# A change to a kernel

A Trainium2 kernel in raw Bass. Each change is traced through the code before it is run; then its result is given, and at the end why.

## The inputs

The reference program's inputs, by name, type and shape:

~~~text
x: float32 [4, 256, 256]
ctx_2048: float32 [4, 256, 256]
L0_ffn_router_weight: float32 [16, 256]
L0_ffn_router_bias: float32 [16]
L0_ffn_gate_up_proj: float32 [16, 256, 512]
L0_ffn_gate_up_proj_bias: float32 [16, 512]
L0_ffn_down_proj: float32 [16, 256, 256]
L0_ffn_down_proj_bias: float32 [16, 256]
~~~

## The kernel

This version passes the check below. Parts that the changes do not touch are left out, as marked.

~~~python
import math
from contextlib import ExitStack
import concourse.bass as bass
from concourse import mybir
F32 = mybir.dt.float32
F32R = mybir.dt.float32r
BF16 = mybir.dt.bfloat16
F16 = mybir.dt.float16
U32 = mybir.dt.uint32
I32 = mybir.dt.int32
ALU = mybir.AluOpType
ACT = mybir.ActivationFunctionType
AX = mybir.AxisListType
P = 128
# ... lines 15 to 18 left out
TOP_K = 4
WARM_UP = 36
def xattn_moe(nc, x, ctx_in, w_router, b_router, w_gu, b_gu, w_dn, b_dn, score_dram, out):
    B, S, D = x.shape
    E = w_router.shape[0]
    H = 16
    HD = D // H
    PAIRS = H // 2
    T = B * S
    NT = T // P
    TB = S // P
    KD = D // P
    F = w_dn.shape[1]
    FD = F // P
    SC = 1.0 / HD ** 0.5
    ST = 64
    UNITS = 6
    W = KD * 2 * F + FD * D
    NB = T * TOP_K // P + E - 1
    NB_PAD = NB + NB % 2
    XG = 6
    ST_RING, P_RING = 4, 12
    assert (B, TB, KD, FD, E, P * 8) == (4, 2, 2, 2, 16, T)
    y_dram = nc.dram_tensor("y_rows", (T + P, D + E), F32, kind="Internal").ap()
    acc = [nc.dram_tensor(f"acc_rows{j}", (T + P, D), F32, kind="Internal").ap() for j in range(2)]
    with ExitStack() as es:
        def sb(name, shape, dt=F32):
            return es.enter_context(nc.sbuf_tensor(name, shape, dt))
        def sem(name):
            return es.enter_context(nc.semaphore(name))
        ps = es.enter_context(nc.psum_tensor("ps", [P, 8, 512], F32))
        SCORE, WORK, PVB = (0, 1, 2, 3), (4, 5, 6), 7
        ident = sb("ident", [P, P])
# ... lines 52 to 54 left out
        tok_id = sb("tok_id", [P, NT])
        pad_id = sb("pad_id", [P, 1])
        row_i = sb("row_i", [P, 1], I32)
        row_e = sb("row_e", [P, 1], I32)
        row_j = sb("row_j", [P, 1], I32)
        row_0 = sb("row_0", [P, 1])
        row_f = sb("row_f", [P, 1])
        row_thr = sb("row_thr", [P, 1])
        expert_of = sb("expert_of", [P, P], F32R)
        before_b = sb("before_b", [P, P], BF16)
        ones_b = sb("ones_b", [P, P], BF16)
# ... lines 66 to 79 stand in the diff
        y = y_ext[:, :, 0:D]
        stats = sb("stats", [P, NT, 6])
        mv = sb("mv", [P, NT, 2])
        neg_half = sb("neg_half", [P, TB])
        var_eps = sb("var_eps", [P, 2, NT])
        rstd = sb("rstd", [P, 2, NT])
        q_norm = sb("q_norm", [P, 2, TB, D])
        q_t = sb("q_t", [P, 2, PAIRS, S], F32R)
        k_t = sb("k_t", [P, 2, PAIRS, S], F32R)
        v_aug = sb("v_aug", [P, 2, TB, H, 32])
        neg_max = sb("neg_max", [P, 2, TB, 2, 2, 4])
        max_t = stacks[0:PAIRS, 2 * half_st:E * W - 10 * W].rearrange("p (a h s) -> p a h s", a=2, h=2).bitcast(F32R)
        o_t = sb("o_t", [P, 4, S])
        r_den = sb("r_den", [P, TB, H])
        attn = sb("attn", [P, TB, D])
        y_hi = sb("y_hi", [P, KD, 2, S], F32R)
        y_lo = sb("y_lo", [P, KD, 2, S], F32R)
# ... lines 97 to 104 stand in the diff
        idx_f = sb("idx_f", [P, NT, TOP_K])
        logit_d = sb("logit_d", [P, NT, E])
        logit_e = sb("logit_e", [P, NT, E])
        top_s = sb("top_s", [P, NT])
        top_r = sb("top_r", [P, NT])
        onehot = sb("onehot", [P, NT * TOP_K, E])
        picked = sb("picked", [P, NT * TOP_K, E])
        mask = sb("mask", [P, NT, E], BF16)
        mask_rep = sb("mask_rep", [P, NT, E, 8], BF16)
        rank_i = sb("rank_i", [P, NT * TOP_K], I32)
        low_i = sb("low_i", [P, NT * TOP_K], I32)
        high_i = sb("high_i", [P, NT * TOP_K], I32)
        low_f = sb("low_f", [P, NT * TOP_K])
        vblk_f = sb("vblk_f", [P, NT * TOP_K])
        low_hot = stacks[:, 4 * W:4 * W + NT * TOP_K * P // 2].bitcast(F16).rearrange("p (j n) -> p j n", n=P)
        vblk_hot = sb("vblk_hot", [P, NT * TOP_K, P], F16)
# ... lines 121 to 127 left out
        xg = ctx_tok.rearrange("p t d -> p (t d)")[:, 0:XG * (D + E)].rearrange("p (r n) -> p r n", r=XG)
        v_flat = v_aug.rearrange("p a t h c -> p (a t h c)")
        gate = v_flat[:, 0:2 * F].rearrange("p (r f) -> p r f", r=2)
        sig = v_flat[:, 2 * F:4 * F].rearrange("p (r f) -> p r f", r=2)
        up = v_flat[:, 4 * F:6 * F].rearrange("p (r f) -> p r f", r=2)
        glu = v_flat[:, 6 * F:8 * F].rearrange("p (r f) -> p r f", r=2)
        o_flat = o_t.rearrange("p g s -> p (g s)")
        hid = o_flat[:, 0:2 * F].rearrange("p (r f) -> p r f", r=2)
        hid_t = o_flat[:, 2 * F:4 * F].rearrange("p (r k n) -> p r k n", r=2, k=FD)
        x_t = q_norm.rearrange("p a t d -> p (a t d)")[:, 0:3 * D].rearrange("p (r k n) -> p r k n", r=3, k=KD)
        o_sb = x_tok[:, 0:3, :]
        parts = w_all[:, 0:3, :].rearrange("p e n -> p (e n)")[:, 0:2 * NT * D].rearrange("p (s t d) -> p s t d", s=2, t=NT)
        x_in = [sem(f"x_in{b}") for b in range(B)]
        ctx_dma = [sem(f"ctx_in{b}") for b in range(B)]
        small_in = sem("small_in")
        bias_in = sem("bias_in")
# ... lines 144 to 165 left out
        exp_done = sem("exp_done")
        sel_done = sem("sel_done")
        pv_done = sem("pv_done")
        o_evac = sem("o_evac")
        y_ready = sem("y_ready")
        yhi_ready = sem("yhi_ready")
        raw_b_zero = sem("raw_b_zero")
        ffn_consts = sem("ffn_consts")
        tables_ready = sem("tables_ready")
        bias_ready = sem("bias_ready")
# ... lines 176 to 181 stand in the diff
        mask_rep_ready = sem("mask_rep_ready")
        score_ready = sem("score_ready")
        y_out = sem("y_out")
        rank_full = sem("rank_full")
        count_full = sem("count_full")
        vblk_ready = sem("vblk_ready")
        vblk_hot_ready = sem("vblk_hot_ready")
        low_hot_ready = sem("low_hot_ready")
# ... lines 190 to 217 left out
        def slot(b):
# ... lines 219 to 221 left out
            if b + 1 < B:
                new = b + 1
                order = [("T", new, (0, 1, 2)), ("V", old, (4,)), ("T", new, (3, 4, 5)), ("V", old, (5,)),
                         ("S", b, (0,)), ("V", old, (6,)), ("T", new, (6,)), ("V", old, (7,)),
                         ("X", new, (0, 1)), ("S", b, (1,)), ("X", new, (2, 3)), ("S", b, (2,)),
                         ("O", old, (0, 1)), ("X", new, (4, 5)), ("T", new, (7,)), ("S", b, (3, 4)),
                         ("X", new, (6, 7)), ("V", b, (0,)), ("M", new, (0,)), ("X", new, (8, 9)),
                         ("V", b, (1,)), ("X", new, (10, 11)), ("S", b, (5,)), ("V", b, (2, 3)),
                         ("M", new, (1,))]
                if b == 0:
                    order.remove(("T", new, (3, 4, 5)))
                    order[1:1] = [("M", b, (1,)), ("T", new, (3, 4, 5))]
                if b == 2:
                    order.append(("Y", 0, (0,)))
            else:
                order = [("S", b, (0,)), ("V", old, (4, 5, 6, 7)), ("Y", 1, (0,)),
                         ("S", b, (1,)), ("O", old, (0, 1)), ("L", 0, (0,)), ("S", b, (2, 3, 4)),
                         ("V", b, (0,)), ("S", b, (5,)), ("V", b, (1, 2, 3)), ("R", 0, (0,)), ("V", b, (4,)),
                         ("Y", 2, (0,)), ("V", b, (5, 6, 7)), ("O", b, (0, 1))]
            return [u for kind, batch, numbers in order if batch >= 0 for u in of(kind, batch, numbers)]
        first = (("T", (0, 1, 2, 3, 4, 5)), ("X", (0, 1)), ("T", (6,)), ("X", (2, 3)), ("T", (7,)),
                 ("X", (4, 5, 6, 7, 8, 9, 10, 11)), ("M", (0,)))
        steps = [(kind, 0, n) for kind, numbers in first for n in numbers]
        for b in range(B):
            steps += [u for u in slot(b) if u not in steps]
        late = [("L", 1, 0), ("Y", B - 1, 0), ("R", 1, 0), ("L", 2, 0), ("R", 2, 0)]
        PARTS = [(0, NT // 2), (NT // 2, NT - TB), (NT - TB, NT)]
        def t_use(n):
            return (n // 2) % 2, n // 4, n % 2
        def x_use(n):
# ... lines 252 to 255 left out
            return 1, n % 2, 4 * half + 2 * (n // 2), 2, S
# ... lines 257 to 266 left out
        for kind, b, n in uses:
            if kind == "T" and by_act(n):
# ... lines 269 to 278 left out
        bank_of, before = [], []
        last_use = {}
        free, preamble = WORK + SCORE, None
        for u in steps + late:
            if u[0] == "S" and preamble is None:
# ... lines 284 to 303 left out
        def queries_out(eng, b, n):
            t, half, _ = t_use(n)
            u = ("T", b, n)
            eng.wait_ge(work_full, slot_of[u] + 1)
            if b >= 2:
                eng.wait_ge(st_full, 2 * UNITS * (b - 1))
            dst = q_t[:, b % 2, 4 * half:4 * half + 4, t * P:(t + 1) * P]
            src = ps[:, work_bank(u), :].rearrange("p (a q) -> p a q", a=4)
            if by_act(n):
                eng.activation(dst, src, ACT.Copy).then_inc(work_act, 1)
            else:
                eng.tensor_copy(dst, src).then_inc(work_dve, 1)
        def pairs_of(part):
            lo, hi = PARTS[part]
            return range(lo * TOP_K, hi * TOP_K)
        block = es.enter_context(nc.Block())
        @block.sync
        def _(sp):
            def load_weights(e, done):
                sp.dma_start(w_all[:, e, 0:KD * 2 * F].rearrange("p (k n) -> p k n", k=KD),
                             w_gu[e].rearrange("(k p) n -> p k n", p=P)).then_inc(done, 16)
                sp.dma_start(w_all[:, e, KD * 2 * F:W].rearrange("p (k n) -> p k n", k=FD),
                             w_dn[e].rearrange("(k p) n -> p k n", p=P)).then_inc(done, 16)
            for b in range(B):
                sp.dma_start(x_tok[:, TB * b:TB * b + TB, :], x[b].rearrange("(t p) d -> p t d", p=P)
                             ).then_inc(x_in[b], 16)
                if b >= 1:
                    sp.dma_start(ctx_tok[:, TB * b:TB * b + TB, :], ctx_in[b].rearrange("(t p) d -> p t d", p=P)
# ... lines 332 to 337 stand in the diff
                for half in range(2):
                    sp.wait_ge(*emptied[slot_of[("M", b, half)]])
                    for s in range(2):
                        sp.dma_start(q_t[64 * s + 32:64 * s + 33, b % 2, 4 * half:4 * half + 4, :].bitcast(F32),
                                     max_t[4 * s:4 * s + 4, b % 2, half, :].bitcast(F32)
                                     ).then_inc(max_rows[b % 2][half], 16)
                    if b == 0 and half == 1:
# ... lines 345 to 351 stand in the diff
                            sp.wait_ge(small_t, 1)
                        load_weights(e, w_early)
                    if b == B - 1 and half == 0:
                        sp.wait_ge(bias_ready, 1)
                        load_weights(5, w_early)
                    if b == 2 and half == 0:
# ... lines 358 to 365 stand in the diff
            for e in range(10, 14):
                load_weights(e, w_late)
# ... lines 368 to 373 stand in the diff
                sp.wait_ge(y_ready, hi)
                sp.wait_ge(score_ready, part + 1)
                sp.dma_start(y_dram[lo * P:hi * P, :].rearrange("(t p) d -> p t d", p=P),
                             y_ext[:, lo:hi, :]).then_inc(y_out, 16)
            for b in range(B - 1):
                x1_out(b)
            y_rows(0)
            sp.wait_ge(pv_done, 2 * B)
# ... lines 382 to 389 stand in the diff
                load_weights(e, w_last)
            sp.wait_ge(dn_done, NB)
            for s in (1, 0):
                sp.wait_ge(added[s], 16 * ((NB + 1 - s) // 2))
                for j in range(4):
                    sp.dma_start(parts[:, s, 2 * j:2 * j + 2, :],
                                 acc[s][2 * j * P:(2 * j + 2) * P, :].rearrange("(t p) d -> p t d", p=P)
                                 ).then_inc(back[j], 16)
            for j in range(4):
                sp.wait_ge(sum_ready, j + 1)
                sp.dma_start(out[j].rearrange("(t p) d -> p t d", p=P), parts[:, 0, 2 * j:2 * j + 2, :]
                             ).then_inc(out_dma, 16)
            sp.wait_ge(out_dma, 64)
        @block.gpsimd
        def _(pool):
            done = [0]
            def step(ins):
                done[0] += 1
                ins.then_inc(pool_step, 1)
            def settle():
                pool.wait_ge(pool_step, done[0])
            step(pool.memset(ident[:, :], 0.0))
            settle()
            pool.affine_select(out=ident[:, :], in_=ident[:, :], compare_op=ALU.not_equal, fill=1.0, base=0,
                               pattern=[[-1, P]], channel_multiplier=1).then_inc(consts, 1)
            step(pool.memset(neg_half[:, :], -0.5))
            def rsqrt(b, which):
                pool.wait_ge(var_ready, B * which + b + 1)
# ... lines 418 to 427 left out
            def dup(b):
# ... lines 429 to 432 left out
                pool.tensor_scalar(qs[:, :, 48:64], qs[:, :, 0:16].bitcast(F32), 1.0, 1.0, ALU.mult, ALU.mult
                                   ).then_inc(stack_dup, 1)
                pool.tensor_scalar(ks[:, :, 16:32], ks[:, :, 0:16].bitcast(F32), 1.0, 1.0, ALU.mult, ALU.mult
                                   ).then_inc(stack_dup, 1)
            def values(b):
# ... lines 438 to 440 left out
                for t in range(TB):
                    pool.tensor_scalar(v_aug[:, b % 2, t, :, 0:HD],
                                       ctx_tok[:, TB * b + t, :].rearrange("p (h d) -> p h d", h=H),
                                       1.0, 1.0, ALU.mult, ALU.mult).then_inc(v_ready, 1)
            def select(u):
                pool.wait_ge(exp_done, u + 1)
                w, n = (S, 2) if u % UNITS < 4 else (P, 4)
# ... lines 448 to 450 left out
            def ffn_tables():
                pool.iota(iota_c[:, :], pattern=[[1, P]], base=0, channel_multiplier=0,
                          allow_small_or_imprecise_dtypes=True).then_inc(ffn_consts, 1)
                pool.iota(tok_id[:, :], pattern=[[P, NT]], base=1, channel_multiplier=1,
                          allow_small_or_imprecise_dtypes=True).then_inc(ffn_consts, 1)
                pool.iota(pad_id[:, :], pattern=[[0, 1]], base=T + 1, channel_multiplier=1,
# ... lines 457 to 460 left out
                step(pool.memset(sel_e[:, :], 0.0))
            def ffn_selects():
# ... lines 463 to 465 left out
                for row in (0, 32, 64):
                    settle()
                    step(pool.affine_select(out=sel_e[:, :], in_=sel_e[:, :], compare_op=ALU.not_equal,
                                            fill=1.0, base=-row, pattern=[[-1, E]], channel_multiplier=1))
                settle()
                pool.memset(bias_w[:, :], 0.0).then_inc(ffn_consts, 1)
                pool.memset(zeros[:, :], 0.0).then_inc(zero_rows, 1)
            def counted(part):
                lo, hi = PARTS[part]
                pool.wait_ge(mask_ready, part + 1)
                pool.tensor_copy(mask_rep[:, lo:hi, :, :],
                                 mask[:, lo:hi, :].unsqueeze(3).to_broadcast([P, hi - lo, E, 8])
                                 ).then_inc(mask_rep_ready, 1)
# ... lines 479 to 485 stand in the diff
            stack_pads(1)
            rsqrt(0, 0)
            dup(0)
            step(pool.memset(ident_b[:, :], 0.0))
            step(pool.memset(mask_diag[:, :, :], 0.0))
            settle()
            pool.affine_select(out=ident_b[:, :], in_=ident_b[:, :], compare_op=ALU.not_equal, fill=1.0, base=0,
# ... lines 493 to 495 left out
            for b in range(1, B):
# ... lines 497 to 504 left out
            pool.memset(raw_b[:, :], 0.0).then_inc(raw_b_zero, 1)
            ffn_selects()
            values(1)
            for kind, b, n in steps:
                if kind == "S":
                    u = 2 * UNITS * b + 2 * n
                    select(u)
                    select(u + 1)
                    if n == 2 and 2 <= b + 1 < B:
# ... lines 514 to 516 left out
                    if n == 2 and b + 2 < B:
# ... lines 518 to 521 left out
            rsqrt(B - 1, 1)
# ... lines 523 to 527 left out
            def gather(i):
                pool.indirect_dma_start(out=xg[:, i % XG, :], out_offset=None, in_=y_dram[:, :],
                                        in_offset=bass.IndirectOffsetOnAxis(ap=slot_tok[:, i:i + 1], axis=0)
                                        ).then_inc(x_got[i % XG], 16)
            def add_rows(i):
                pool.wait_ge(o_ready, i + 1)
                fwait(pool, added[i % 2], 16 * (i // 2))
                pool.indirect_dma_start(out=acc[i % 2][:, :],
                                        out_offset=bass.IndirectOffsetOnAxis(ap=slot_tok[:, i:i + 1], axis=0),
                                        in_=o_sb[:, i % 3, :], in_offset=None, compute_op=ALU.add
                                        ).then_inc(added[i % 2], 16)
            pool.wait_ge(slot_tok_ready, 1)
# ... lines 540 to 545 stand in the diff
                if i + XG < NB:
                    gather(i + XG)
        @block.scalar
        def _(act):
            act.dma_start(ctx_tok[:, 0:TB, :], ctx_in[0].rearrange("(t p) d -> p t d", p=P)
                          ).then_inc(ctx_dma[0], 16)
            def stack_high(b):
                par = b % 2
                if b >= 2:
                    act.wait_ge(work_full, slot_of[("T", b - 2, 7)] + 1)
# ... lines 556 to 558 left out
                act.activation(ks[:, :, 0:16], ctx_tok[:, TB * b:TB * b + TB, :]
                               .rearrange("p t (h d) -> p (t h) d", h=H), ACT.Copy).then_inc(stack_hi, 1)
                act.wait_ge(q_norm_ready, TB * (b + 1))
                act.activation(qs[:, :, 0:16], q_norm[:, par, :, :]
                               .rearrange("p t (h d) -> p (t h) d", h=H), ACT.Copy).then_inc(stack_hi, 1)
            def keys_out(b, n):
                t, half, _ = t_use(n)
                u = ("T", b, n)
                act.wait_ge(work_full, slot_of[u] + 1)
                if b >= 2:
                    act.wait_ge(st_full, 2 * UNITS * (b - 1))
                src = ps[:, work_bank(u), :].rearrange("p (a q) -> p a q", a=4)
                act.activation(k_t[:, b % 2, 4 * half:4 * half + 4, t * P:(t + 1) * P], src, ACT.Copy
                               ).then_inc(work_act, 1)
            def exp_unit(u):
                act.wait_ge(st_full, u + 1)
                if u >= P_RING:
                    act.wait_ge(pv_done, u // UNITS - 1)
                act.activation(prob[:, u % P_RING, :], ps[:, u % ST_RING, :], ACT.Exp,
                               scale=SC).then_inc(exp_done, 1)
            def output_t(b, s2):
# ... lines 580 to 582 left out
                act.activation(o_t[:, 2 * s2:2 * s2 + 2, :], ps[:, PVB, :].rearrange("p (g q) -> p g q", g=2),
                               ACT.Copy).then_inc(o_evac, 1)
            def tokens_high(b):
# ... lines 586 to 588 left out
                act.activation(y_hi[:, :, b % 2, :],
                               ps[:, work_bank(("Y", b, 0)), :].rearrange("p (k s) -> p k s", k=KD), ACT.Copy
                               ).then_inc(yhi_ready, 1)
            def top_exp(part):
                lo, hi = PARTS[part]
                act.wait_ge(topd_ready, part + 1)
                act.activation(logit_e[:, lo:hi, :], logit_d[:, lo:hi, :], ACT.Exp).then_inc(tope_ready, 1)
            stack_high(0)
            for kind, b, n in steps:
                if kind == "T" and by_act(n) and t_use(n)[2] == 0:
                    queries_out(act, b, n)
                elif kind == "T" and by_act(n):
# ... lines 601 to 603 left out
                elif kind == "S":
                    exp_unit(2 * UNITS * b + 2 * n)
                    exp_unit(2 * UNITS * b + 2 * n + 1)
                    if n == 2 and b + 2 < B:
                        stack_high(b + 2)
                    if n == 5 and b == B - 1:
                        top_exp(0)
                elif kind == "V" and n % 4 == 3:
# ... lines 612 to 622 stand in the diff
                act.activation(x_t[:, i % 3, :, :], ps[:, 2 + i % 2, 0:D].rearrange("p (k n) -> p k n", k=KD),
                               ACT.Copy).then_inc(xt_ready, 1)
            def sigmoid(i):
                act.wait_ge(g_ready, i + 1)
                fwait(act, glu_ready, i - 1)
                act.activation(sig[:, i % 2, :], gate[:, i % 2, :], ACT.Sigmoid, scale=ALPHA).then_inc(sig_ready, 1)
            def h_turned(i):
                act.wait_ge(ht_full, i + 1)
                fwait(act, dn_done, i - 1)
                act.activation(hid_t[:, i % 2, :, :], ps[:, 4 + i % 2, 0:F].rearrange("p (k n) -> p k n", k=FD),
                               ACT.Copy).then_inc(ht_ready, 1)
            def weighted(i):
                if i == 0:
                    act.wait_ge(block_e_ready, 1)
                    act.wait_ge(acc_in, 16 * (2 + B))
# ... lines 638 to 640 left out
                act.activation(o_sb[:, i % 3, :], ps[:, 6 + i % 2, 0:D], ACT.Copy,
                               scale=xg[:, i % XG, bass.ds(e + D, 1)]).then_inc(o_ready, 1)
# ... lines 643 to 654 left out
        def _(dve):
            done = [0]
            def step(ins):
                done[0] += 1
                ins.then_inc(dve_step, 1)
            def settle():
                dve.wait_ge(dve_step, done[0])
            def row_stats(i):
                step(dve.bn_stats(stats[:, i, :], x_tok[:, i, :]))
# ... lines 664 to 670 left out
            def normalise(dst, i, which):
                return dve.tensor_scalar(dst, x_tok[:, i, :], mv[:, i, 0:1], rstd[:, which, i:i + 1],
                                         ALU.subtract, ALU.mult)
            def tokens(b):
                dve.wait_ge(rstd_ready, B + b + 1)
                dve.wait_ge(v_ready, TB * (b + 1))
                for i in range(TB * b, TB * b + TB):
                    normalise(y[:, i, :], i, 1).then_inc(y_ready, 1)
# ... lines 679 to 693 left out
            def max_rows_t(b, half):
# ... lines 695 to 698 left out
                dve.tensor_copy(max_t[:, b % 2, half, :], ps[0:PAIRS, work_bank(u), 0:S]).then_inc(work_dve, 1)
            def attn_out(b):
# ... lines 701 to 709 left out
                for t in range(TB):
                    dve.tensor_tensor(attn[:, t, :].rearrange("p (h d) -> p h d", h=H), banks[t][:, :, 0:HD],
                                      r_den[:, t, :].unsqueeze(2).to_broadcast([P, H, HD]), ALU.mult
                                      ).then_inc(work_dve, 1)
            def x1_rows(b):
                for t in range(TB):
                    i = TB * b + t
                    dve.wait_ge(*emptied[slot_of[("O", b, t)]])
                    dve.tensor_tensor(x_tok[:, i, :], x_tok[:, i, :], attn[:, t, :], ALU.add).then_inc(x1_ready, 1)
# ... lines 719 to 733 left out
            def block_tables():
                dve.wait_ge(ffn_consts, 5)
                step(dve.tensor_copy(iota_h[:, :], iota_c[:, :]))
                step(dve.tensor_scalar(row_j[:, :], row_i[:, :], 7, None, ALU.bitwise_and))
                step(dve.tensor_scalar(row_e[:, :], row_i[:, :], 3, None, ALU.logical_shift_right))
                settle()
                step(dve.tensor_scalar(row_0[:, :], row_j[:, :], 0.0, None, ALU.is_equal))
                step(dve.tensor_copy(row_f[:, :], row_e[:, :]))
                settle()
                dve.tensor_copy(expert_of[:, :], row_f[:, :].to_broadcast([P, P])).then_inc(tables_ready, 1)
# ... lines 744 to 750 stand in the diff
                step(dve.tensor_copy(bias_w[0:32, :], bias_1[0:32, :]))
                step(dve.tensor_tensor(mid_b[:, :], raw_b[:, :], bias_1[:, :], ALU.subtract))
            def bias_low():
                settle()
                step(dve.tensor_copy(bias_1[:, :], mid_b[:, :]))
                settle()
                step(dve.tensor_copy(bias_w[32:64, :], bias_1[32:64, :]))
                dve.tensor_tensor(bias_w[64:96, :], mid_b[64:96, :], bias_1[64:96, :], ALU.subtract
                                  ).then_inc(bias_ready, 1)
            def router_logit(part):
                lo, hi = PARTS[part]
                m = hi - lo
                t = slice(lo, hi)
# ... lines 764 to 768 left out
                step(dve.tensor_tensor(logits[:, t, :], lg[:, :, 0:E],
                                       br_sb[:, :].unsqueeze(1).to_broadcast([P, m, E]), ALU.add))
# ... lines 771 to 774 left out
                for i in range(lo, hi):
                    step(dve.max(top8[:, i, :], logits[:, i, :]))
            def router_top(part):
                lo, hi = PARTS[part]
                m = hi - lo
                t = slice(lo, hi)
                tk = slice(lo * TOP_K, hi * TOP_K)
                settle()
                dve.tensor_tensor(logit_d[:, t, :], logits[:, t, :], top8[:, t, 0:1].to_broadcast([P, m, E]),
                                  ALU.subtract).then_inc(topd_ready, 1)
                for i in range(lo, hi):
                    step(dve.max_index(idx8[:, i, :], top8[:, i, :], logits[:, i, :]))
                settle()
                step(dve.tensor_copy(idx_f[:, t, :], idx8[:, t, 0:TOP_K]))
                settle()
                step(dve.tensor_tensor(onehot[:, tk, :], iota_c[:, 0:E].unsqueeze(1).to_broadcast([P, m * TOP_K, E]),
                                       idx_f[:, t, :].rearrange("p t k -> p (t k)").unsqueeze(2)
                                       .to_broadcast([P, m * TOP_K, E]), ALU.is_equal))
                settle()
                dve.tensor_reduce(mask[:, t, :], onehot[:, tk, :].rearrange("p (t k) e -> p t e k", k=TOP_K),
                                  AX.X, ALU.max).then_inc(mask_ready, 1)
            def router_scores(part):
                lo, hi = PARTS[part]
                m = hi - lo
                t = slice(lo, hi)
                dve.wait_ge(tope_ready, part + 1)
                dve.wait_ge(mask_ready, part + 1)
                step(dve.tensor_tensor(logit_d[:, t, :], logit_e[:, t, :], mask[:, t, :], ALU.mult))
# ... lines 803 to 807 left out
                dve.tensor_tensor(y_ext[:, t, D:D + E], logit_d[:, t, :],
                                  top_r[:, t].unsqueeze(2).to_broadcast([P, m, E]), ALU.mult).then_inc(score_ready, 1)
            def places(part):
                lo, hi = PARTS[part]
                m = hi - lo
                t = slice(lo, hi)
                tk = slice(lo * TOP_K, hi * TOP_K)
# ... lines 815 to 818 left out
                dve.tensor_tensor(picked[:, tk, :].rearrange("p (t k) e -> p t k e", k=TOP_K),
                                  onehot[:, tk, :].rearrange("p (t k) e -> p t k e", k=TOP_K),
                                  ranks.unsqueeze(2).to_broadcast([P, m, TOP_K, E]), ALU.mult).then_inc(work_dve, 1)
# ... lines 822 to 824 left out
                step(dve.tensor_scalar(high_i[:, tk], rank_i[:, tk], 7, None, ALU.logical_shift_right))
                step(dve.tensor_scalar(low_i[:, tk], rank_i[:, tk], P - 1, None, ALU.bitwise_and))
                settle()
                dve.scalar_tensor_tensor(vblk_f[:, tk], idx_f[:, t, :].rearrange("p t k -> p (t k)"), 8.0,
                                         high_i[:, tk], ALU.mult, ALU.add).then_inc(vblk_ready, 1)
                step(dve.tensor_copy(low_f[:, tk], low_i[:, tk]))
            def hot_lows(part):
                settle()
# ... lines 833 to 845 stand in the diff
                step(dve.tensor_scalar(live_f[:, :], ps[:, 3, 0:1], row_thr[:, :], None, ALU.is_gt))
                settle()
                dve.tensor_copy(live_b[:, :], live_f[:, :]).then_inc(live_ready, 1)
            def picks():
                dve.wait_ge(place_full, 1)
                settle()
                step(dve.tensor_copy(row_0[:, :], ps[:, 3, 8:9]))
                settle()
                dve.tensor_scalar(pick[:, :], iota_c[:, 0:NB_PAD], row_0[:, :], live_f[:, :], ALU.is_equal, ALU.mult
                                  ).then_inc(pick_ready, 1)
            def slot_tokens():
                dve.wait_ge(slot_full, 1)
                step(dve.tensor_scalar(pad_f[:, :], ps[:, 3, 0:NB_PAD], 0.5, pad_id[:, :], ALU.is_lt, ALU.mult))
# ... lines 859 to 866 left out
            for b in range(1, B):
# ... lines 868 to 873 left out
            for b in range(1, B):
                variance(b, 0)
            for kind, b, n in steps:
                if kind == "T" and t_use(n)[2] == 0:
# ... lines 878 to 901 left out
                elif kind == "S":
                    if n == 2 and b + 2 < B:
# ... lines 904 to 916 left out
            tokens(B - 1)
            router_top(1)
            tokens_low(B - 1)
# ... lines 920 to 931 left out
            def gate_out(i):
                dve.wait_ge(gu_done, i + 1)
                fwait(dve, glu_ready, i - 1)
                dve.tensor_scalar(gate[:, i % 2, :], ps[:, i % 2, 0:2 * F:2], LIMIT, None, ALU.min
                                  ).then_inc(g_ready, 1)
            def up_out(i):
                fwait(dve, h_ready, i - 1)
                dve.tensor_scalar(up[:, i % 2, :], ps[:, i % 2, 1:2 * F:2], LIMIT, -LIMIT, ALU.min, ALU.max
                                  ).then_inc(u_ready, 1)
            def gated(i):
                dve.wait_ge(sig_ready, i + 1)
                fwait(dve, h_ready, i - 1)
                dve.tensor_tensor(glu[:, i % 2, :], gate[:, i % 2, :], sig[:, i % 2, :], ALU.mult
                                  ).then_inc(glu_ready, 1)
            def hidden(i):
# ... lines 947 to 949 left out
                dve.scalar_tensor_tensor(hid[:, i % 2, :], up[:, i % 2, :], 1.0, glu[:, i % 2, :], ALU.add, ALU.mult
# ... lines 951 to 961 left out
        def _(pe):
# ... lines 963 to 967 left out
            def stacks_t(b, n):
# ... lines 969 to 973 left out
                bank = claim(("T", b, n))
                src = (q_stack, k_stack)[which]
                for j in range(4):
                    pair = 4 * half + j
                    tr = pe.transpose(ps[:, bank, j * P:(j + 1) * P],
                                      src[:, b % 2, t, 2 * pair:2 * pair + 2, :].bitcast(F32)
                                      .rearrange("p h c -> p (h c)"), ident[:, :])
                tr.then_inc(work_full, 1)
            def row_scores(b, n):
# ... lines 983 to 986 left out
                if n % 6 == 0:
                    for m in range(4):
                        pe.wait_ge(*emptied[slot_of[("T", b, 4 * (n // 6) + m)]])
                if n == 0:
                    pe.wait_ge(consts, 15)
                for j in range(np_):
                    for s in range(2):
                        rows = slice(64 * s, 64 * s + 64)
                        pe.matmul(ps[:, banks[s], j * keys:(j + 1) * keys],
                                  q_t[rows, b % 2, p0 + j, t * P:(t + 1) * P],
                                  k_t[rows, b % 2, p0 + j, 0:keys], start=(j == 0), stop=True,
                                  skip_group_check=True)
                for s in range(2):
                    diag = ps[:, banks[s], :].rearrange("p (a k) -> p a k", k=keys)[:, :, keys - P:keys]
                    pe.matmul(diag, ident_b[:, :], mask_diag[:, 0:np_, :], start=False, stop=True,
                              skip_group_check=True).then_inc(work_full, 1)
            def maxima_t(b, half):
                bank = claim(("M", b, half))
                pe.wait_ge(*emptied[slot_of[("X", b, 6 * half + 5)]])
                for t in range(TB):
                    tr = pe.transpose(ps[0:PAIRS, bank, t * P:(t + 1) * P],
                                      neg_max[:, b % 2, t, half, :, :].rearrange("p s a -> p (s a)"), ident[:, :])
                tr.then_inc(work_full, 1)
            def scores(b, n):
                if n % 3 == 0:
                    pe.wait_ge(max_rows[b % 2][n // 3], 32 * (b // 2 + 1))
                u = 2 * UNITS * b + 2 * n
                s2, i = n // 3, 2 * (n % 3)
                fwait(pe, exp_done, u + 2 - ST_RING)
# ... lines 1016 to 1019 left out
                w = S - q0
                for j in range(np_):
                    pair = 4 * s2 + p0 + j
                    for s in range(2):
                        rows = slice(64 * s, 64 * s + 64)
                        mm = pe.matmul(ps[:, (u + s) % ST_RING, j * w:(j + 1) * w],
                                       k_t[rows, b % 2, pair, kt * P:(kt + 1) * P],
                                       q_t[rows, b % 2, pair, q0:S], start=True, stop=True)
                        if j == np_ - 1:
                            mm.then_inc(st_full, 1)
            def weigh(b, n):
                g, gg, s2 = n // 2, (n // 2) % 2, n // 4
                sg = 2 * b + s2
                col = (g % 2) * S
                pe.wait_ge(sel_done, UNITS * (sg + 1))
# ... lines 1035 to 1038 left out
                if n % 4 == 0:
                    fwait(pe, o_evac, sg)
                for j in (0, 1) if n % 2 == 0 else (2, 3):
# ... lines 1042 to 1044 left out
                    p0 = prob[:, (sg * UNITS + 2 * gg + s) % P_RING, a * S:(a + 1) * S]
                    p1 = prob[:, (sg * UNITS + 4 + s) % P_RING, (2 * gg + a) * P:(2 * gg + a + 1) * P]
                    pe.matmul(ps[rows, PVB, col:col + S], v_aug[:, b % 2, 0, h, :], p0, start=True, stop=True,
                              skip_group_check=True)
                    mm = pe.matmul(ps[rows, PVB, col + P:col + S], v_aug[:, b % 2, 1, h, :], p1,
                                   start=False, stop=True, skip_group_check=True)
                if n % 4 == 3:
                    mm.then_inc(pv_done, 1)
            def output(b, t):
                bank = claim(("O", b, t))
                pe.wait_ge(o_evac, 2 * (b + 1))
                for g in range(4):
                    tr = pe.transpose(ps[:, bank, g * P:(g + 1) * P], o_t[:, g, t * P:(t + 1) * P], ident[:, :])
                tr.then_inc(work_full, 1)
            def tokens_t(b):
                bank = claim(("Y", b, 0))
                pe.wait_ge(y_ready, TB * (b + 1))
                for k in range(KD):
                    for t in range(TB):
                        tr = pe.transpose(ps[:, bank, (TB * k + t) * P:(TB * k + t + 1) * P],
                                          y[:, TB * b + t, k * P:(k + 1) * P], ident[:, :])
                tr.then_inc(work_full, 1)
            def router_logits(part):
                lo, hi = PARTS[part]
                bank = claim(("L", part, 0))
                pe.wait_ge(*emptied[slot_of[("Y", (hi - 1) // TB, 0)]])
                for i in range(lo, hi):
                    for k in range(KD):
                        for half in (y_hi, y_lo):
                            mm = pe.matmul(ps[:, bank, (i - lo) * 2 * E:(i - lo + 1) * 2 * E],
                                           half[:, k, (i // TB) % 2, (i % TB) * P:(i % TB + 1) * P], wr_t[:, k, :],
                                           start=(k == 0 and half is y_hi), stop=(k == KD - 1 and half is y_lo))
                mm.then_inc(work_full, 1)
            def ranks(part):
                lo, hi = PARTS[part]
# ... lines 1080 to 1083 left out
                mm = pe.matmul(ps[:, bank, 0:(hi - lo) * E], before_b[:, :], mask[:, lo:hi, :].rearrange("p t e -> p (t e)"),
                               start=True, stop=True, skip_group_check=True)
                for t in range(hi - 1):
                    at = max(t + 1, lo)
                    mm = pe.matmul(ps[:, bank, (at - lo) * E:(hi - lo) * E].rearrange("p (t e) -> p t e", e=E), ones_b[:, :],
                                   mask[:, t, :].unsqueeze(1).to_broadcast([P, hi - at, E]),
                                   start=False, stop=True, skip_group_check=True)
                mm.then_inc(work_full, 1)
            def counts():
                pe.wait_ge(mask_rep_ready, len(PARTS))
                pe.wait_ge(exp_done, 2 * UNITS * B)
                for t in range(NT):
                    mm = pe.matmul(ps[:, 3, 0:1], mask_rep[:, t, :, :].rearrange("p e j -> p (e j)"), ones_b[:, 0:1],
                                   start=(t == 0), stop=(t == NT - 1))
                mm.then_inc(count_full, 1)
# ... lines 1099 to 1101 left out
            def slots(part):
                pe.wait_ge(vblk_hot_ready, PARTS[part][1] * TOP_K)
                pe.wait_ge(low_hot_ready, part + 1)
                if part == 0:
                    pe.wait_ge(exp_done, 2 * UNITS * B)
                for j in pairs_of(part):
                    mm = pe.matmul(ps[:, 2, 0:P], vblk_hot[:, j, :], low_hot[:, j, :], start=(j == 0),
                                   stop=(j == NT * TOP_K - 1))
                if part == len(PARTS) - 1:
                    mm.then_inc(slots_full, 1)
            def block_slots():
                pe.wait_ge(pick_ready, 1)
                pe.wait_ge(tables_ready, 1)
                pe.matmul(ps[:, 3, 64:64 + NB_PAD], expert_of[:, :], pick[:, :], start=True, stop=True,
                          skip_group_check=True)
                pe.wait_ge(slots_t_ready, 1)
                pe.matmul(ps[:, 3, 0:NB_PAD], slots_t[:, :], pick[:, :], start=True, stop=True,
                          skip_group_check=True).then_inc(slot_full, 1)
            pe.wait_ge(consts, 1)
            for _ in range(WARM_UP):
                pe.transpose(ps[:, SCORE[0], 0:P], ident[:, :], ident[:, :])
            pe.wait_ge(small_in, 32)
            for k in range(KD):
                tr = pe.transpose(ps[:, 7, k * E:(k + 1) * E], wr_sb[:, k * P:(k + 1) * P], ident[0:E, 0:E])
            tr.then_inc(small_t, 1)
            for kind, b, n in steps:
                if kind == "T":
# ... lines 1129 to 1133 left out
                elif kind == "S":
                    scores(b, n)
                elif kind == "V":
                    weigh(b, n)
                elif kind == "O":
                    output(b, n)
                elif kind == "Y":
                    tokens_t(b)
                elif kind == "L":
# ... lines 1143 to 1149 stand in the diff
            slots(0)
            ranks(2)
            counts()
            places()
# ... lines 1154 to 1159 stand in the diff
                for k in range(KD):
                    tr = pe.transpose(ps[:, 2 + i % 2, k * P:(k + 1) * P], xg[:, i % XG, k * P:(k + 1) * P], ident[:, :])
                tr.then_inc(xt_full, 1)
            def gate_up(i):
                if i == 0:
                    pe.wait_ge(bias_ready, 1)
                    pe.wait_ge(w_early, 6 * 32)
                if i == 6:
                    pe.wait_ge(w_mid, 4 * 32)
                if i == 10:
                    pe.wait_ge(w_late, 4 * 32)
# ... lines 1171 to 1179 stand in the diff
                    mm = pe.matmul(o, x_t[:, i % 3, k, :],
                                   w_all[:, bass.ds(e, 1), k * 2 * F:(k + 1) * 2 * F].rearrange("p a n -> p (a n)"),
                                   start=False, stop=(k == KD - 1))
                mm.then_inc(gu_done, 1)
            def h_turn(i):
                pe.wait_ge(h_ready, i + 1)
                fwait(pe, ht_ready, i - 1)
                for f in range(FD):
                    tr = pe.transpose(ps[:, 4 + i % 2, f * P:(f + 1) * P], hid[:, i % 2, f * P:(f + 1) * P], ident[:, :])
                tr.then_inc(ht_full, 1)
            def down(i):
# ... lines 1191 to 1204 stand in the diff
            x_turn(1)
            for i in range(NB + 2):
                if i < NB:
                    gate_up(i)
                if i >= 2:
                    down(i - 2)
                if 1 <= i <= NB:
                    h_turn(i - 1)
# ... lines 1213 to 1233 left out
~~~

## The check

Each version is built for the chip and then run in the instruction-level simulator with its race detector on. The run must end, and the outputs must be finite and agree with the reference within bounds. A version can fail by a data race, a semaphore race, a deadlock, NaN or inf, wrong values, a read of memory that it has not written, or a refusal by the build. The simulator fills memory that was never written with NaN and refuses most reads of bytes that still belong to an earlier tile. The race detector takes semaphore waits and drains, with what follows from them, as order. Queue order serves between TensorE's matmuls and transposes, except in the row-tile case below; on another engine it does not order a compute instruction's write after an earlier compute instruction's read, whatever the distance. It also counts as data races, when nothing orders them, two engines on one PSUM bank and 32-partition quadrant, reads included; two matmuls from different row tiles of one tiling mode into one bank and quadrant; and two Pool instructions in which different Q7 cores both read or both write the same 16 partitions, the cores being counted from each operand's start partition. A wait on an engine's compute instruction covers its earlier compute instructions. Most reads of SBUF or PSUM bytes last written under another tensor's name are refused, padding included.

## Change 1, to the kernel above

~~~diff
--- before.py
+++ after.py
@@ -66,14 +66,16 @@
         sel_e = sb("sel_e", [P, E], BF16)
         iota_h = sb("iota_h", [P, P], F16)
         zeros = sb("zeros", [P, D + E])
+        b_down = sb("b_down", [P, D])
+        score_t = sb("score_t", [P, NT // 2, P])
         w_all = sb("w_all", [P, E, W])
         prob = w_all[:, 6:10, :].rearrange("p e (a n) -> p (e a) n", n=512)
         stacks = w_all[:, 10:16, :].rearrange("p e n -> p (e n)")
         half_st = 2 * TB * H * ST
         q_stack = stacks[:, 0:half_st].rearrange("p (a t h c) -> p a t h c", a=2, t=TB, h=H).bitcast(F32R)
         k_stack = stacks[:, half_st:2 * half_st].rearrange("p (a t h c) -> p a t h c", a=2, t=TB, h=H).bitcast(F32R)
-        raw_b = w_all[:, 5, 0:2 * F + D]
-        mid_b = w_all[:, 5, 2 * F + D:2 * (2 * F + D)]
+        raw_b = w_all[:, 5, 0:2 * F]
+        mid_b = w_all[:, 5, 2 * F:4 * F]
         x_tok = sb("x_tok", [P, NT, D])
         ctx_tok = sb("ctx_tok", [P, NT, D])
         y_ext = sb("y_ext", [P, NT, D + E])
@@ -97,8 +99,8 @@
         wr_sb = w_all[0:E, 4, 0:D]
         br_sb = sb("br_sb", [P, E])
         wr_t = sb("wr_t", [P, KD, 2 * E], F32R)
-        bias_w = sb("bias_w", [P, 2 * F + D], BF16)
-        bias_1 = sb("bias_1", [P, 2 * F + D], BF16)
+        bias_w = sb("bias_w", [P, 2 * F], BF16)
+        bias_1 = sb("bias_1", [P, 2 * F], BF16)
         logits = sb("logits", [P, NT, E])
         top8 = sb("top8", [P, NT, 8])
         idx8 = sb("idx8", [P, NT, 8], U32)
@@ -176,6 +178,12 @@
         zero_rows = sem("zero_rows")
         x1_ready = sem("x1_ready")
         acc_in = sem("acc_in")
+        x1_out_done = [sem(f"x1_out{b}") for b in range(B)]
+        b_down_in = sem("b_down_in")
+        score_t_full = sem("score_t_full")
+        score_t_ready = sem("score_t_ready")
+        b_rows_full = sem("b_rows_full")
+        b_rows_ready = sem("b_rows_ready")
         topd_ready = sem("topd_ready")
         tope_ready = sem("tope_ready")
         mask_ready = sem("mask_ready")
@@ -332,6 +340,7 @@
                                  ).then_inc(ctx_dma[b], 16)
             sp.dma_start(wr_sb[:, :], w_router[:, :]).then_inc(small_in, 16)
             sp.dma_start(br_sb[:, :], b_router.partition_broadcast(P)).then_inc(small_in, 16)
+            sp.dma_start(b_down[0:E, :], b_dn[:, :]).then_inc(b_down_in, 16)
             load_weights(0, w_early)
             load_weights(1, w_early)
             for b in range(B):
@@ -345,7 +354,6 @@
                         sp.wait_ge(raw_b_zero, 1)
                         for j in range(3):
                             sp.dma_start(raw_b[32 * j:32 * j + E, 0:2 * F], b_gu[:, :]).then_inc(bias_in, 16)
-                            sp.dma_start(raw_b[32 * j:32 * j + E, 2 * F:2 * F + D], b_dn[:, :]).then_inc(bias_in, 16)
                     if 2 * b + half < 3:
                         e = 2 + 2 * b + half
                         if e == 4:
@@ -358,8 +366,7 @@
                         sp.wait_ge(zero_rows, 1)
                         sp.dma_start(y_dram[T:T + P, :], zeros[:, :]).then_inc(y_out, 16)
                         sp.dma_start(acc[0][T:T + P, :], zeros[:, 0:D]).then_inc(acc_in, 16)
-                        sp.dma_start(acc[1].rearrange("(t p) d -> p t d", p=P),
-                                     zeros[:, 0:D].unsqueeze(1).to_broadcast([P, NT + 1, D])).then_inc(acc_in, 16)
+                        sp.dma_start(acc[1][T:T + P, :], zeros[:, 0:D]).then_inc(acc_in, 16)
             sp.wait_ge(work_full, slot_of[("T", B - 1, 7)] + 1)
             for half in range(2):
                 sp.wait_ge(max_rows[1][half], 64)
@@ -368,6 +375,10 @@
             def x1_out(b):
                 sp.wait_ge(x1_ready, TB * (b + 1))
                 sp.dma_start(acc[0][b * S:(b + 1) * S, :].rearrange("(t p) d -> p t d", p=P),
+                             x_tok[:, TB * b:TB * b + TB, :]).then_inc(x1_out_done[b], 16)
+            def b_rows_out(b):
+                sp.wait_ge(b_rows_ready, b + 1)
+                sp.dma_start(acc[1][b * S:(b + 1) * S, :].rearrange("(t p) d -> p t d", p=P),
                              x_tok[:, TB * b:TB * b + TB, :]).then_inc(acc_in, 16)
             def y_rows(part):
                 lo, hi = PARTS[part]
@@ -382,8 +393,12 @@
             for e in range(6, 10):
                 load_weights(e, w_mid)
             x1_out(B - 1)
+            b_rows_out(0)
+            b_rows_out(1)
             y_rows(1)
             y_rows(2)
+            b_rows_out(2)
+            b_rows_out(3)
             sp.wait_ge(slots_full, 1)
             sp.wait_ge(x_got[3], 16)
             for e in range(14, 16):
@@ -479,7 +494,8 @@
             def hot_blocks(part, pairs):
                 pool.wait_ge(vblk_ready, part + 1)
                 for j in pairs:
-                    pool.tensor_scalar(vblk_hot[:, j, :], iota_h[:, :], vblk_f[:, j:j + 1], None, ALU.is_equal
+                    pool.tensor_scalar(vblk_hot[:, j, :], iota_h[:, :], vblk_f[:, j:j + 1],
+                                       tok_id[:, j // TOP_K:j // TOP_K + 1], ALU.is_equal, ALU.mult
                                        ).then_inc(vblk_hot_ready, 1)
             stack_pads(0)
             ffn_tables()
@@ -540,6 +556,8 @@
             pool.wait_ge(y_out, 16 * (1 + len(PARTS)))
             for i in range(XG):
                 gather(i)
+            for b in range(B):
+                pool.wait_ge(x1_out_done[b], 16)
             pool.wait_ge(acc_in, 16 * (2 + B))
             for i in range(NB):
                 add_rows(i)
@@ -612,11 +630,31 @@
                     output_t(b, n // 4)
                 elif kind == "Y":
                     tokens_high(b)
+            def scores_turned(part):
+                lo, hi = PARTS[part]
+                act.wait_ge(score_t_full, part + 1)
+                if part > 0:
+                    act.wait_ge(b_rows_full, 2)
+                act.activation(score_t[0:E, lo % 4:lo % 4 + hi - lo, :], ps[0:E, PVB, 0:(hi - lo) * P]
+                               .rearrange("p (t n) -> p t n", n=P), ACT.Copy).then_inc(score_t_ready, 1)
+            def b_rows(b):
+                act.wait_ge(b_rows_full, b + 1)
+                act.wait_ge(x1_out_done[b], 16)
+                act.wait_ge(y_ready, TB * (b + 1))
+                act.activation(x_tok[:, TB * b:TB * b + TB, :], ps[:, b % 2, :].rearrange("p (t d) -> p t d", t=TB),
+                               ACT.Copy).then_inc(b_rows_ready, 1)
+            scores_turned(0)
+            b_rows(0)
             tokens_high(B - 1)
+            b_rows(1)
             top_exp(1)
             top_exp(2)
             act.wait_ge(slots_full, 1)
             act.activation(slots_t[:, :], ps[:, 2, 0:P], ACT.Copy).then_inc(slots_t_ready, 1)
+            scores_turned(1)
+            scores_turned(2)
+            b_rows(2)
+            b_rows(3)
             def x_turned(i):
                 act.wait_ge(xt_full, i + 1)
                 fwait(act, gu_done, i - 2)
@@ -744,7 +782,7 @@
                 step(dve.scalar_tensor_tensor(row_thr[:, :], row_j[:, :], float(P), row_0[:, :], ALU.mult,
                                               ALU.subtract))
             def bias_high():
-                dve.wait_ge(bias_in, 96)
+                dve.wait_ge(bias_in, 48)
                 dve.wait_ge(ffn_consts, 7)
                 step(dve.tensor_copy(bias_1[:, :], raw_b[:, :]))
                 settle()
@@ -833,13 +871,13 @@
                 if part == 0:
                     dve.wait_ge(work_full, slot_of[("T", B - 1, 7)] + 1)
                 for j in pairs_of(part):
-                    ins = dve.tensor_scalar(low_hot[:, j, :], iota_h[:, :], low_f[:, j:j + 1],
-                                            tok_id[:, j // TOP_K:j // TOP_K + 1], ALU.is_equal, ALU.mult)
+                    ins = dve.tensor_scalar(low_hot[:, j, :], iota_h[:, :], low_f[:, j:j + 1], None, ALU.is_equal)
                 ins.then_inc(low_hot_ready, 1)
             def hot_highs(part, pairs):
                 dve.wait_ge(vblk_ready, part + 1)
                 for j in pairs:
-                    dve.tensor_scalar(vblk_hot[:, j, :], iota_h[:, :], vblk_f[:, j:j + 1], None, ALU.is_equal
+                    dve.tensor_scalar(vblk_hot[:, j, :], iota_h[:, :], vblk_f[:, j:j + 1],
+                                      tok_id[:, j // TOP_K:j // TOP_K + 1], ALU.is_equal, ALU.mult
                                       ).then_inc(vblk_hot_ready, 1)
             def live_blocks():
                 dve.wait_ge(count_full, 1)
@@ -1143,7 +1181,31 @@
                     router_logits(b)
                 elif kind == "R":
                     ranks(b)
+            def scores_t(part):
+                lo, hi = PARTS[part]
+                pe.wait_ge(score_ready, part + 1)
+                if part == 0:
+                    pe.wait_ge(o_evac, 2 * B)
+                else:
+                    pe.wait_ge(score_t_ready, part)
+                for t in range(lo, hi):
+                    tr = pe.transpose(ps[0:E, PVB, (t - lo) * P:(t - lo + 1) * P], y_ext[:, t, D:D + E], ident[:, :])
+                tr.then_inc(score_t_full, 1)
+            def down_rows(b):
+                pe.wait_ge(score_t_ready, max(b, 1))
+                if b == 0:
+                    pe.wait_ge(b_down_in, 16)
+                    pe.wait_ge(exp_done, 2 * UNITS * B)
+                if b >= 2:
+                    pe.wait_ge(b_rows_ready, b - 1)
+                for t in range(TB):
+                    mm = pe.matmul(ps[:, b % 2, t * D:(t + 1) * D], score_t[0:E, (TB * b + t) % 4, :], b_down[0:E, :],
+                                   start=(t == 0), stop=True, skip_group_check=True)
+                mm.then_inc(b_rows_full, 1)
             router_logits(1)
+            scores_t(0)
+            down_rows(0)
+            down_rows(1)
             tokens_t(B - 1)
             ranks(1)
             router_logits(2)
@@ -1154,6 +1216,10 @@
             slots(1)
             slots(2)
             block_slots()
+            scores_t(1)
+            scores_t(2)
+            down_rows(2)
+            down_rows(3)
             def x_turn(i):
                 pe.wait_ge(x_got[i % XG], 16 * (i // XG + 1))
                 fwait(pe, xt_ready, i - 1)
@@ -1171,9 +1237,11 @@
                 if i == 14:
                     pe.wait_ge(w_last, 2 * 32)
                 e = pe.value_load(block_e[0:1, i:i + 1], min_val=0, max_val=E - 1)
+                if i < 2:
+                    pe.wait_ge(b_rows_ready, B)
                 fwait(pe, u_ready, i - 1)
                 o = ps[:, i % 2, :]
-                pe.matmul(o, sel_e[:, bass.ds(e, 1)].to_broadcast([P, P]), bias_w[:, 0:2 * F],
+                pe.matmul(o, sel_e[:, bass.ds(e, 1)].to_broadcast([P, P]), bias_w[:, :],
                           start=True, stop=False)
                 pe.wait_ge(xt_ready, i + 1)
                 for k in range(KD):
@@ -1191,14 +1259,12 @@
                 e = pe.value_load(block_e[0:1, i:i + 1], min_val=0, max_val=E - 1)
                 fwait(pe, o_ready, i - 1)
                 o = ps[:, 6 + i % 2, 0:D]
-                pe.matmul(o, sel_e[:, bass.ds(e, 1)].to_broadcast([P, P]), bias_w[:, 2 * F:2 * F + D],
-                          start=True, stop=False)
                 pe.wait_ge(ht_ready, i + 1)
                 for f in range(FD):
                     at = KD * 2 * F + f * D
                     mm = pe.matmul(o, hid_t[:, i % 2, f, :],
                                    w_all[:, bass.ds(e, 1), at:at + D].rearrange("p a n -> p (a n)"),
-                                   start=False, stop=(f == FD - 1))
+                                   start=(f == 0), stop=(f == FD - 1))
                 mm.then_inc(dn_done, 1)
             pe.wait_ge(block_e_ready, 1)
             x_turn(0)
~~~

### Trace

1. Hunks in order.
 - Allocation: new `b_down` [P,256] and `score_t` [P,4,128]; `raw_b` and `mid_b` narrow to 512 columns of `w_all[:, 5]`.
 - `bias_w` and `bias_1` narrow to [P,512] BF16.
 - Nine new semaphores: four in `x1_out_done`, then `b_down_in`, `score_t_full`, `score_t_ready`, `b_rows_full`, `b_rows_ready`.
 - SP: `b_down[0:E]` load; the three `b_dn` bias loads go; `acc[1]` gets zeros only in rows T..T+P; `x1_out` signals `x1_out_done[b]`; new `b_rows_out` writes `acc[1]` from `x_tok` and signals `acc_in`.
 - Pool: `hot_blocks` takes the `tok_id` factor; new waits on `x1_out_done`.
 - ACT: `scores_turned` (bank 7 to `score_t`), `b_rows` (banks 0 and 1 to `x_tok`).
 - DVE: `bias_in` threshold 48; `tok_id` moves from `low_hot` to `vblk_hot`.
 - PE: `scores_t` (bank 7), `down_rows` (banks 0 and 1), a wait in `gate_up`, and no bias matmul in `down`.

2. Space. Sizes: T=1024, S=256, NT=8, D=256, F=256, W=1536, NB=47, NB_PAD=48. Bytes per partition: `w_all` 98304; `x_tok`, `ctx_tok`, `y_ext` 25088; `q_t`, `k_t` 32768; `v_aug` 8192; `q_norm`, `o_t`, `y_hi`, `y_lo` 16384; `attn` 2048; `vblk_hot` 8192; these sum to 190976. `onehot`, `picked`, `mask_rep` 6144; `mask` 256; logits trio 1536; `top8`, `idx8`, `idx_f`, `top_s`, `top_r` 704; five index rows 640; `bias_w`, `bias_1` 2048; `b_down`, `score_t` 3072; `zeros` 1088; `ident`, `expert_of`, `before_b`, `ones_b`, `iota_h` 1792; `wr_t`, `br_sb`, `sel_e`, `tok_id` 384; stats group 392; `neg_max`, `r_den` 384; seven one-column tensors 28. Total 209444. The left-out declarations, judged from their uses (`ident_b`, `mask_diag`, `iota_c`, `slots_t`, and four 48-wide rows), add about 3.1 KB, near 212520. The limit after the descriptor scratch is about 208 KiB. It is tight but fits on this estimate, even with small tensors rounded to 32 bytes (about 280 more). Unseen lines keep a small doubt.

3. Bias path. `raw_b` rows now receive three DMAs, 3×16 = 48, matching `dve.wait_ge(bias_in, 48)`. `mid_b` ends at column 1024, below 1536. `load_weights(5)` still waits for `bias_ready`. `gate_up` reads `bias_w[:, :]`, 512 wide, one bank. Closed.

4. Does moving `tok_id` alter `slots`? The product `vblk_hot[:, j]` by `low_hot[:, j]` sums the same single term; ids run 1..1024, exact in F16. Pool now reads `tok_id`: it was written by its own iota with `ffn_consts`. DVE's `block_tables` waits `ffn_consts` 5 before making `iota_h`, and `hot_blocks` waits `vblk_ready` from DVE. `hot_blocks` already reads that `iota_h`, so the `vblk_ready` chain covers it. Both pointer scalars are F32, as one instruction requires.

5. `scores_t(0)`: tiles 0..3, four transposes of [128,16] to `ps[0:E, 7, 0:512]`, exactly 2 KiB. Is bank 7 free? `o_evac` 2B=8 covers every `output_t` read. The source columns are covered by `score_ready` 1. `scores_turned(0)` writes `score_t` slots 0..3 after `score_t_full` 1. Part 1 waits `score_t_ready` 1, part 2 waits 2, so no transpose meets an ACT read in bank 7.

6. Is `score_t` overwritten early? Part 1 has lo=4, slots 0:2; part 2 has lo=6, slots 2:4. ACT waits `b_rows_full` 2, meaning both early `down_rows` finished. `down_rows(2)` reads slots 0,1 after `score_t_ready` 2; `down_rows(3)` reads 2,3 after 3. Closed by the `b_rows_full` 2 wait and `max(b, 1)`.

7. `down_rows`: b=0 uses bank 0, b=1 bank 1, after `exp_done` 48 (every ACT read of the score banks). b=2 waits `b_rows_ready` 1, b=3 waits 2. Start is set only for t=0: it clears the bits of the whole bank, and t=1 writes columns 256..511 where bits are clear, so it overwrites. That is the Trainium skill's PSUM rule. Both operands are F32 with 16 rows from partition 0, and `b_down_in` covers the load. `counts` and `slots` use banks 3 and 2. The allocation of late work banks is in left-out lines; the printed tuple for work is (4,5,6).

8. `b_rows(b)` overwrites `x_tok`. Readers: the `x1_out` DMA, closed by `x1_out_done[b]`; DVE `normalise` in `tokens(b)` and statistics before it, closed by `y_ready` 2(b+1), since a wait covers earlier DVE instructions. It follows `x1_rows` transitively. Next, `weighted` writes `o_sb`, which is `x_tok[:, 0:3]`, while `b_rows_out(0)` and `(1)` may be reading. ACT waits `acc_in` 16*(2+B)=96: two pad DMAs and four `b_rows_out`, 6×16=96. Closed.

9. DRAM: `acc[1]` rows 0..1023 come from the four `b_rows_out`, pads from the zero DMA. Pool waits all of `acc_in` before scattering. `acc[0]` rows no longer count in `acc_in`, but Pool waits each `x1_out_done[b]`. Intermediate counts of `acc_in` are never used.

10. FFN entry: `gate_up(0)` and `(1)` write banks 0 and 1 after `b_rows_ready` 4. `down(1)` writes bank 7; `scores_turned(2)` precedes `b_rows(3)` on ACT, and PE has waited for the latter. `down` now starts its group with `start=(f == 0)`; f=1 accumulates. The `o_ready` wait stays ahead of it.

11. Deadlock, early part. SP reaches `b_rows_out(0)` after `x1_out(B-1)`; ACT `b_rows(0)` needs PE `down_rows(0)` and `x1_out_done[0]`, both earlier. ACT then runs `tokens_high(3)`, which needs PE `tokens_t(3)`, placed after `down_rows(1)`. Neither early `down_rows` waits for `b_rows_ready`. The remaining question is whether DVE issues `router_scores(0)` before `tokens_low(B-1)`; otherwise PE `scores_t(0)` would hold `tokens_t(3)` for ever. The call is in left-out lines. Printed signs are `top_exp(0)` at the last S unit, `("R", 0)` inside the steps, and `y_rows(0)` before the middle weight loads. They agree with an early call but do not prove it.

12. Deadlock, late part. SP `y_rows(1)` and `(2)` need `top_exp(1)` and `(2)`, issued after `b_rows(1)`, which waits on nothing later in SP. ACT then waits `slots_full`, whose producers do not need SP past `y_rows`. `slots_t_ready` is raised before `scores_turned(1)`, so `block_slots` completes; only then does PE issue `scores_t(1)`. `b_rows(3)` needs `x1_out_done[3]`, already issued. `b_rows_out(3)` precedes SP's wait on `slots_full`, with no cycle.

13. Arithmetic. Each block formerly added score × bias; the new `acc[1]` start holds the sum over experts of score × `b_dn`. Unselected scores are zero through the `mask` product. The bias rows go to token order, as `acc` expects, and the final sum of `acc[0]` and `acc[1]` includes them once.

14. Weighing. No printed line yields a fault. The riskiest new access is ACT overwriting `x_tok`, closed by `act.wait_ge(x1_out_done[b], 16)` and the `y_ready` wait, with later reuse closed by `acc_in` 96. What is left is the unseen DVE position of `router_scores(0)` and the narrow space margin. The forecast is a pass.

Verdict before the run: it passes the check (chance of passing: 84 in 100).

### Result

The version passed the check. It also gave the right result on a Trainium2 chip.

## Why change 1 passed

A near version failed with a data race:

~~~text
PsumBankConflict: PSUM bank conflict (core 0): PE WRITE(ps) and the earlier Activation READ(ps) both use PSUM bank 0, partitions 0-31, and nothing orders them: the earlier instruction is Activation instruction #99 and engine PE is only synchronized with Activation instructions through #98.
Prior Instruction I-1071 : ACT Activation wait:S[y_ready]>=6 out=[dt.float32@x_tok_set+1024:[[2048, 128], [1, 512]]] in=[dt.float32@ps_set:[[4096, 128], [1, 512]], 0, 1, 0] func=ActivationFunctionType.Copy  update:S[b_rows_ready]++1
[cut]
~~~

From that version to this one:

~~~diff
--- before.py
+++ after.py
@@ -1238,4 +1238,6 @@
                     pe.wait_ge(w_last, 2 * 32)
                 e = pe.value_load(block_e[0:1, i:i + 1], min_val=0, max_val=E - 1)
+                if i < 2:
+                    pe.wait_ge(b_rows_ready, B)
                 fwait(pe, u_ready, i - 1)
                 o = ps[:, i % 2, :]
~~~

The easiest break is the handover of PSUM banks 0 and 1. After `block_slots`, `down_rows(2)` fills bank 0 and `down_rows(3)` bank 1; ACT reads them in `b_rows(2)` and `b_rows(3)`. `gate_up(0)` then opens bank 0 with a `start=True` bias matmul that stands before `pe.wait_ge(xt_ready, i + 1)`, so the later wait cannot protect it. The added `pe.wait_ge(b_rows_ready, B)` waits for 4, all four copies, and covers both banks.

The near version lacks that wait. Its message names an ACT copy waiting `y_ready>=6` with output at `x_tok_set+1024`: TB*(2+1) = 6 and 4*256 = 1024, hence `b_rows(2)`, instruction #99. PE is synchronized through #98, likely `scores_turned(2)`, which stands just before it and which `down_rows(3)` awaits by `score_t_ready` 3. `b_rows_ready` had been awaited only to 2. The PE write is not identified; likely it is the bias matmul of `gate_up(0)`. The deciding rule, that two engines on one bank and quadrant need an order, comes from the check and message; the Trainium skill's PSUM page makes the collision a hardware error. The near version on a chip: not run.

The trace in hindsight. The forecast was right. Step 10 decided it: "after `b_rows_ready` 4" is the handover that the near version lacks, though the step does not say that the `xt_ready` wait comes too late for the bias matmul. Step 14 ranks the `x_tok` overwrite as riskiest; that access is closed as step 8 states.

The recount gives 209444 bytes, `acc_in` 96, `exp_done` 48 and nine semaphores again.

Step 2 estimated left-out declarations, step 7 left the late work banks unseen, and step 11 left the place of `router_scores(0)` unseen. The passing build settles the space; the passing run settles, for the simulator, that no deadlock or bank conflict arose there. The correct chip result agrees.

To carry over. When PSUM banks pass from a new phase to an existing loop, check that the loop's first write, here a bias matmul ahead of the operand wait, follows a wait for the last reader of each bank. A wait placed later in the same loop body does not protect it.
